# A change to a kernel

A Trainium2 kernel in raw Bass. Each change is traced through the code before it is run; then its result is given, and at the end why.

## The inputs

From the reference program:

~~~python
kernel_name = 'mk_conv_preact_d1_conv_nchw384_946706'
_drawn_inputs = setup_inputs
def setup_inputs(seed: int = 0):
    np.random.seed(seed)
    _w = jnp.asarray
    def _rec_inputs():
        import jax
        import jax.numpy as jnp
        _gk = jax.random.key(seed)
        x = -4.65e-05 + 0.9999 * jax.random.normal(jax.random.fold_in(_gk, 1), (32, 384, 64, 64), jnp.float32)
        return x
    x = _rec_inputs()
    def _L0_conv_setup():
        import jax, jax.numpy as jnp
        from jax import lax
        import numpy as np
        H, W = (64, 64)
        K = 5
        SIGMA = 0.5
        CHAN_PER_POS = 8
        INIT_STRIDE = 16
        BATCH = 32
        def _num_offsets(h, w, s):
            ny = (h - s) // s * 2 + 1
            nx = (w - s) // s * 2 + 1
            return (ny, nx, ny * nx - 1)
        def _displace(x, off_int):
            _, _, _, h, w = x.shape
            def shift_one(xp, dxy):
                dx, dy = (dxy[0], dxy[1])
                ys = jnp.arange(h) - dy
                xs = jnp.arange(w) - dx
                ym = (ys >= 0) & (ys < h)
                xm = (xs >= 0) & (xs < w)
                ysc = jnp.clip(ys, 0, h - 1)
                xsc = jnp.clip(xs, 0, w - 1)
                out = xp[:, :, ysc][:, :, :, xsc]
                return out * (ym[:, None] & xm[None, :]).astype(xp.dtype)
            return jax.vmap(shift_one, in_axes=(1, 0), out_axes=1)(x, off_int)
        key = jax.random.key(seed)
        k1, k2 = jax.random.split(key)
        ny, nx, npos = _num_offsets(H, W, INIT_STRIDE)
        C = npos * CHAN_PER_POS
        x = jax.random.normal(k1, (BATCH, C, H, W), dtype=jnp.float32)
        offs = []
        for ih in range(-(ny // 2), ny // 2 + 1):
            for iw in range(-(nx // 2), nx // 2 + 1):
                if ih == 0 and iw == 0:
                    continue
                offs.append([iw * INIT_STRIDE, ih * INIT_STRIDE])
        offset = jnp.asarray(np.array(offs, dtype=np.float32))
        offset = offset + jax.random.uniform(k2, offset.shape, dtype=jnp.float32, minval=-0.4, maxval=0.4)
        return {'x': x, 'offset': offset}
    _L0_conv_all = _L0_conv_setup()
    _L0_conv_in = {k: v for k, v in _L0_conv_all.items() if k in ('offset', )}
    del _L0_conv_all
    return {
        "x": x,
        "L0_conv_offset": _L0_conv_in["offset"],
    }
def setup_inputs(seed=0):
    import zlib
    import numpy as np
    out = dict(_drawn_inputs(seed))
    spreads = {}
    factors = {}
    for name, (base, spread) in spreads.items():
        noise = np.random.default_rng([zlib.crc32(name.encode()), seed]).standard_normal(out[name].shape)
        drawn = base * np.exp(spread * noise) if base else spread * noise
        out[name] = jnp.asarray(drawn.astype(out[name].dtype))
    for name, factor in factors.items():
        out[name] = (out[name] * factor).astype(out[name].dtype)
    return out
~~~

## The kernel

This version passes the check below. Parts that the changes do not touch are left out, as marked.

~~~python
import concourse.bass as bass
from concourse import mybir
from contextlib import ExitStack
F32 = mybir.dt.float32
I32 = mybir.dt.int32
ALU = mybir.AluOpType
ACT = mybir.ActivationFunctionType
AX = mybir.AxisListType
BATCH, CH, HW = 32, 384, 64
P = 128
POSITIONS = 48
B = 2
LANES = 4
R = 4
BLOCKS = HW // R
SUPER = 24
NSUPER = CH // SUPER
Q = SUPER // LANES
POS = 3
QP = Q // POS
GROUPS = 2
QG = Q // GROUPS
ROW = R * HW
STEP = Q * ROW
HALF = QG * ROW
CHUNK = 2 * ROW
CHUNKS = QG
STEPS = BATCH // B
# ... lines 29 to 39 stand in the diff
ROUND = 12582912.0
FAR = 200.0
OUT = 1024.0
def displaced_conv(nc: bass.Bass, x: bass.AP, offset: bass.AP, out: bass.AP):
    def tiled(a):
        return a.rearrange("(m b) (s q a) (h r) w -> m b s (a h) q (r w)", b=B, s=NSUPER, q=Q, a=LANES, r=R)
    x_t, out_t = tiled(x), tiled(out)
    off_row = offset.rearrange("(o p) k -> o (p k)", o=1)
    with ExitStack() as ctx:
        def sb(name, shape, dt=F32):
            return ctx.enter_context(nc.sbuf_tensor(name, shape, dt))
        def sem(name):
# ... lines 52 to 70 stand in the diff
        lane_i = sb("lane_i", [P, 1], I32)
        lane = sb("lane", [P, 1])
        half_lane = sb("half_lane", [P, 1])
        low_a = sb("low_a", [P, 1])
# ... lines 75 to 82 left out
        src_i = sb("src_i", [P, R], I32)
# ... lines 84 to 91 left out
        idle = sb("idle", [P, P])
# ... lines 93 to 102 left out
        place = sb("place", [P, POSITIONS, KINDS])
        t_int = sb("t_int", [P, POS, KINDS, HW])
        t_full = sb("t_full", [P, POS, KINDS, HW])
        t_isq = sb("t_isq", [P, POS, KINDS, HW])
        t_fsq = sb("t_fsq", [P, POS, KINDS, HW])
# ... lines 108 to 114 stand in the diff
        bn_done = sem("bn_done")
        summands_free = sem("summands_free")
        copied = sem("copied")
        first_summands = sem("first_summands")
        summands_ready = sem("summands_ready")
        stat_summed = sem("stat_summed")
        first_sums = sem("first_sums")
        sums_ready = sem("sums_ready")
        small = sem("small")
        coef_ready = sem("coef_ready")
        norm0_ready = sem("norm0_ready")
        norm1_ready = sem("norm1_ready")
        norm1_free = sem("norm1_free")
        rows2_free = sem("rows2_free")
        y_done = sem("y_done")
        y_ready = sem("y_ready")
        last_lane_ready = sem("last_lane_ready")
        x_started = sem("x_started")
        x_done = sem("x_done")
        x2_ready = sem("x2_ready")
        result0_ready = sem("result0_ready")
        result1_ready = sem("result1_ready")
# ... lines 137 to 148 left out
        made = sem("made")
        mats_ready = [sem(f"mats{k}_ready") for k in range(POS)]
        half0_ready = sem("half0_ready")
        ax_ready = sem("ax_ready")
# ... lines 153 to 166 stand in the diff
            superblock(NSUPER - 1, tail=True)
        nc_engine = [None]
        @block.sync
        def _(sync):
# ... lines 171 to 174 left out
            for s in range(SLOTS):
                if s == FIRST:
                    sync.wait_ge(y_done, 3)
                load(0, s)
            with sync.Fori(1, NSUPER) as c:
# ... lines 180 to 182 left out
            for s in range(SLOTS):
                sync.wait_ge(stored[s], 16 * B * NSUPER)
        @block.gpsimd
        def _(pool):
            nc_engine[0] = pool
            for a in range(LANES):
                rows = slice(32 * a, 32 * a + 32)
                pool.iota(lane_i[rows], pattern=[[0, 1]], base=0, channel_multiplier=1).then_inc(lanes_made, 1)
                pool.iota(src_i[rows, 0:R], pattern=[[1, R]], base=0, channel_multiplier=R // B).then_inc(lanes_made, 1)
                pool.iota(src_col_i[rows], pattern=[[0, 1]], base=32 * (a % 2), channel_multiplier=1).then_inc(lanes_made, 1)
            for a in range(LANES):
                rows = slice(32 * a, 32 * a + 32)
                pool.iota(grid_i[rows, 0:R, :], pattern=[[1, R], [-1, R], [-R, BLOCKS]], base=int(OUT),
                          channel_multiplier=R // B).then_inc(consts, 1)
# ... lines 197 to 199 left out
            pool.wait_ge(consts, 2 * LANES)
            pool.iota(column_i[:], pattern=[[0, P // B], [1, B]], base=0, channel_multiplier=0).then_inc(consts, 1)
            pool.wait_ge(consts, 2 * LANES + 1)
# ... lines 203 to 205 left out
            pool.wait_ge(consts, 2 * LANES + 3)
            pool.tensor_scalar(ones[:].rearrange("p (n b) -> p n b", b=B), column[:], image[:, 0:1],
                               1.0 / (CHUNKS * P // B), ALU.is_equal, ALU.mult).then_inc(filled, 1)
            pool.tensor_scalar(grid[:, 0:R], grid[:, 0:R], back[:, 0:1], 0.0, ALU.add, ALU.add).then_inc(consts, 1)
            pool.wait_ge(consts, 2 * LANES + 4)
            pool.wait_ge(filled, FILLS)
            def whole_distances(c):
                pool.wait_ge(shifts, 1)
                pool.tensor_tensor(t_int[:], grid[:, None, :, :].to_broadcast([P, POS, KINDS, HW]),
                                   place[:, bass.ds(POS * c, POS), :].unsqueeze(3).to_broadcast([P, POS, KINDS, HW]),
                                   ALU.add).then_inc(dist_ready, 1)
            def full_distances(c):
                pool.wait_ge(fractions, 2)
                pool.wait_ge(dist_ready, 2 * c + 1)
                pool.tensor_tensor(t_full[:], t_int[:],
                                   sub5[:, bass.ds(POS * c, POS), :].unsqueeze(3).to_broadcast([P, POS, KINDS, HW]),
                                   ALU.add).then_inc(dist_ready, 1)
            def fill_rows(c):
                pool.wait_ge(made, c + 1)
                if c is not 0:
                    pool.wait_ge(y_done, STEPS * c)
                pool.sem_inc(rows2_free, 1)
                for part in range(B):
                    filled_k = pool.tensor_scalar(ay[:, POS - 1].rearrange("p r (m b) -> p (r m) b", b=B)[:, :, part],
                                                  t_msk[:, POS - 1, 0:R].rearrange("p r m -> p (r m)"),
                                                  same[:, part:part + 1], 0.0, ALU.mult, ALU.add)
                filled_k.then_inc(mats_ready[POS - 1], STEPS)
            def column_matrices(c):
                pool.wait_ge(made, c + 1)
                if c is not 0:
                    pool.wait_ge(x_done, ADDS * STEPS * c)
# ... lines 237 to 287 stand in the diff
                                   rstd[:, cv, col:col + 1], bias[:, cv, col:col + 1],
# ... lines 289 to 326 stand in the diff
            n = [0]
            def own(ins):
                n[0] += 1
                ins.then_inc(prep, 1)
# ... lines 331 to 334 left out
            def shift_and_fraction():
                for k in range(TAPS):
                    own(dve.memset(tap_at[:, k:k + 1], float(k - TAPS // 2)))
                own(dve.memset(mhalf[:, :], -0.5))
                dve.wait_ge(lanes_made, IOTAS)
                own(nc.vector.tensor_copy(lane[:], lane_i[:]))
                own(nc.vector.tensor_copy(src[:, 0:R], src_i[:]))
                own(nc.vector.tensor_copy(src[:, R:KINDS], src_col_i[:]))
# ... lines 343 to 357 left out
                nc.vector.engine_nop().then_inc(filled, 1)
# ... lines 359 to 369 left out
                nc.vector.engine_nop().then_inc(taps_sq, 1)
# ... lines 371 to 381 left out
                nc.vector.engine_nop().then_inc(shifts, 1)
            def whole_distances(c):
                nc.vector.tensor_tensor(t_int[:], grid[:, None, :, :].to_broadcast([P, POS, KINDS, HW]),
                                        place[:, bass.ds(POS * c, POS), :].unsqueeze(3).to_broadcast([P, POS, KINDS, HW]),
                                        ALU.add).then_inc(dist_ready, 1)
            def full_distances(c):
                dve.wait_ge(dist_ready, 2 * c + 1)
                nc.vector.tensor_tensor(t_full[:], t_int[:],
                                        sub5[:, bass.ds(POS * c, POS), :].unsqueeze(3).to_broadcast([P, POS, KINDS, HW]),
                                        ALU.add).then_inc(dist_ready, 1)
# ... lines 392 to 395 left out
            def all_gains():
# ... lines 397 to 399 left out
                own(nc.vector.tensor_tensor(gain[:], tap_inv[:, :, 0], tap_inv[:, :, 1], ALU.mult))
                settle()
            def values(c):
                dve.wait_ge(exp_ready, c + 1)
                if c is not 0:
                    dve.wait_ge(ax_ready, STEPS * c)
                    for k in range(POS):
                        dve.wait_ge(mats_ready[k], STEPS * c)
                nc.vector.scalar_tensor_tensor(out=t_msk[:].rearrange("p a k w -> p (a k w)"),
                                               in0=t_isq[:].rearrange("p a k w -> p (a k w)"), scalar=4.0,
                                               in1=t_exp[:].rearrange("p a k w -> p (a k w)"),
                                               op0=ALU.is_le, op1=ALU.mult).then_inc(made, 1)
            def fill_image(c):
                dve.wait_ge(made, c + 1)
# ... lines 414 to 504 stand in the diff
            act.wait_ge(consts, 2 * LANES)
            nc.scalar.activation(idle[:], grid_i[:, 0:2, :].rearrange("p k w -> p (k w)"), ACT.Square,
                                 scale=0.7317).then_inc(idle_made, 1)
            act.wait_ge(taps_sq, 1)
            for k in range(TAPS):
                nc.scalar.activation(tap_sq[:, k], sub[:].rearrange("p n k -> p (n k)"), ACT.Square,
                                     bias=tap_at[:, k:k + 1]).then_inc(taps_sq, 1)
            nc.scalar.activation(sub5[:, :, 0:R], sub[:, :, 1:2].to_broadcast([P, POSITIONS, R]),
                                 ACT.Copy).then_inc(fractions, 1)
            nc.scalar.activation(sub5[:, :, R:KINDS], sub[:, :, 0:1], ACT.Copy).then_inc(fractions, 1)
            act.wait_ge(taps_sq, 1 + TAPS)
            nc.scalar.activation(tap_e[:], tap_sq[:], ACT.Exp, scale=-2.0).then_inc(taps_exp, 1)
            def square(c, part):
                source, target = ((t_int, t_isq), (t_full, t_fsq))[part]
                act.wait_ge(dist_ready, 2 * c + part + 1)
                nc.scalar.activation(target[:], source[:], ACT.Square).then_inc(sq_ready, 1)
            def exponential(c):
                act.wait_ge(sq_ready, 2 * c + 2)
                nc.scalar.activation(t_exp[:], t_fsq[:], ACT.Exp, scale=-2.0).then_inc(exp_ready, 1)
            def fill_rows(c, k):
                act.wait_ge(made, c + 1)
                for part in range(1 - k, B):
                    filled_k = nc.scalar.activation(ay[:, k].rearrange("p r (m b) -> p (r m) b", b=B)[:, :, part],
# ... lines 528 to 610 stand in the diff
                    for a in range(LANES):
                        rows = slice(32 * a, 32 * a + 32)
                        last = nc.tensor.matmul(ps[:, v, a, P * k:P * (k + 1)], norm[rows, v, r, P * k:P * (k + 1)],
# ... lines 614 to 682 stand in the diff
    import concourse.bacc as _bacc
    from concourse import mybir as _mybir
    from concourse.bass_utils import run_bass_kernel_spmd as _run
# ... lines 686 to 695 left out
~~~

## The check

Each version is built for the chip and then run in the instruction-level simulator with its race detector on. The run must end, and the outputs must be finite and agree with the reference within bounds. A version can fail by a data race, a semaphore race, a deadlock, NaN or inf, wrong values, a read of memory that it has not written, or a refusal by the build. The simulator fills memory that was never written with NaN and refuses most reads of bytes that still belong to an earlier tile.

## Change 1, to the kernel above

~~~diff
--- before.py
+++ after.py
@@ -29,11 +29,10 @@
 TOTAL = NSUPER * STEPS
 SLOTS = 16
 PAIR = 2
-LEAD = 2
-AHEAD = PAIR * (LEAD + 2)
-RING = 4
+QUAD = 4
+ROUNDS = STEPS // QUAD
+AHEAD = QUAD + 1
 FIRST = 12
-BEHIND = 2
 KINDS = R + 1
 TAPS = 5
 EPS = 1e-5
@@ -52,19 +51,19 @@
             return ctx.enter_context(nc.semaphore(name))
         xin = sb("xin", [P, SLOTS, Q, ROW])
         norm = sb("norm", [P, 2, R, Q * HW])
-        y = sb("y", [P, 2, POS, R, LANES, 32])
-        x2 = sb("x2", [P, 2, QP, ROW])
-        stats = sb("stats", [P, RING, PAIR, CHUNKS, 3 * GROUPS])
-        summands = sb("summands", [P, PAIR, CHUNKS, 3 * GROUPS])
-        both = sb("both", [P, 2, PAIR * GROUPS, 3])
-        mean_sq = sb("mean_sq", [P, 2, PAIR * GROUPS])
-        minus_mean = sb("minus_mean", [P, 2, PAIR * GROUPS])
-        inner = sb("inner", [P, 2, PAIR * GROUPS])
-        spread = sb("spread", [P, 2, PAIR * GROUPS])
-        var = sb("var", [P, 2, PAIR * GROUPS])
-        rstd = sb("rstd", [P, 2, PAIR * GROUPS])
-        bias = sb("bias", [P, 2, PAIR * GROUPS])
-        mhalf = sb("mhalf", [P, PAIR * GROUPS])
+        y = sb("y", [P, QUAD, POS, R, LANES, 32])
+        x2 = sb("x2", [P, QUAD, QP, ROW])
+        stats = sb("stats", [P, 2, QUAD, CHUNKS, 3 * GROUPS])
+        summands = sb("summands", [P, QUAD, CHUNKS, 3 * GROUPS])
+        both = sb("both", [P, 2, QUAD * GROUPS, 3])
+        mean_sq = sb("mean_sq", [P, 2, QUAD * GROUPS])
+        minus_mean = sb("minus_mean", [P, 2, QUAD * GROUPS])
+        inner = sb("inner", [P, 2, QUAD * GROUPS])
+        spread = sb("spread", [P, 2, QUAD * GROUPS])
+        var = sb("var", [P, 2, QUAD * GROUPS])
+        rstd = sb("rstd", [P, 2, QUAD * GROUPS])
+        bias = sb("bias", [P, 2, QUAD * GROUPS])
+        mhalf = sb("mhalf", [P, QUAD * GROUPS])
         ones = sb("ones", [P, P])
         ay = sb("ay", [P, POS, R, P])
         ax = sb("ax", [P, POS, HW])
@@ -108,7 +107,8 @@
         t_exp = sb("t_exp", [P, POS, KINDS, HW])
         t_msk = sb("t_msk", [P, POS, KINDS, HW])
         ps = ctx.enter_context(nc.psum_tensor("ps", [P, 2, LANES, 512], F32))
-        SUMS = slice(POS * P, POS * P + PAIR * GROUPS * 9)
+        FIRST_SUMS = slice(POS * P, POS * P + PAIR * GROUPS * 9)
+        SUMS = slice(POS * P, POS * P + QUAD * GROUPS * 9)
         loaded = [sem(f"loaded{i}") for i in range(SLOTS)]
         stored = [sem(f"stored{i}") for i in range(SLOTS)]
         off_loaded = sem("off_loaded")
@@ -153,14 +153,13 @@
         block = ctx.enter_context(nc.Block())
         SMALLS = 6
         ADDS = 2
-        PAIRS = TOTAL // PAIR
-        SPARE = 1
+        SPARE = 2
         IOTAS = 3 * LANES
         FILLS = 2
-        def run(step):
+        def run(one_round):
             def superblock(c, head=False, tail=False):
-                for s in range(STEPS):
-                    step(c, s, head, tail)
+                for g in range(ROUNDS):
+                    one_round(c, g, head and g == 0, tail and g == ROUNDS - 1)
             superblock(0, head=True)
             with nc_engine[0].Fori(1, NSUPER - 1) as c:
                 superblock(c)
@@ -237,51 +236,62 @@
                 pool.tensor_tensor(ax[:], t_msk[:, :, R, :],
                                    gain[:, bass.ds(POS * c, POS)].unsqueeze(2).to_broadcast([P, POS, HW]),
                                    ALU.mult).then_inc(ax_ready, STEPS)
-            def make_summands(pair, j, early=False):
-                pool.wait_ge(bn_done, PAIR * CHUNKS * (pair + 1))
-                if pair is not 0:
-                    pool.wait_ge(stat_summed, pair)
+            def make_summands(quad, v, early=None):
+                part = slice(0, QUAD) if early is None else slice(PAIR * early, PAIR * (early + 1))
+                if early is None:
+                    pool.wait_ge(bn_done, QUAD * CHUNKS * (quad + 1))
+                    pool.wait_ge(stat_summed, 2 * quad)
+                    number = quad + 2
+                else:
+                    pool.wait_ge(bn_done, PAIR * CHUNKS * (early + 1))
+                    number = early + 1
                 pool.sem_inc(summands_free, 1)
-                source = stats[:, j].rearrange("p t n (g f) -> p (t n g) f", f=3)
-                target = summands[:].rearrange("p t n (g f) -> p (t n g) f", f=3)
+                source = stats[:, v, part].rearrange("p t n (g f) -> p (t n g) f", f=3)
+                target = summands[:, part].rearrange("p t n (g f) -> p (t n g) f", f=3)
                 pool.tensor_scalar(target[:, :, 1:3], source[:, :, 1:3], 1.0, 0.0, ALU.mult, ALU.add).then_inc(copied, 1)
-                pool.wait_ge(copied, pair + 1)
+                pool.wait_ge(copied, number)
                 ready = pool.tensor_tensor(target[:, :, 0:1], source[:, :, 1:2], source[:, :, 1:2], ALU.mult)
-                if early:
+                if early is None:
+                    ready.then_inc(summands_ready, QUAD)
+                else:
                     ready.then_inc(first_summands, 1)
+            def coefficients(quad, v, early=None, used=True):
+                part = slice(0, QUAD * GROUPS)
+                if early is None:
+                    pool.wait_ge(sums_ready, QUAD * quad)
+                    if used:
+                        pool.wait_ge(norm0_ready, QUAD * (quad - 1))
+                        pool.wait_ge(norm1_ready, QUAD * (quad - 1))
+                    number = quad + 1
                 else:
-                    ready.then_inc(summands_ready, PAIR)
-            def coefficients(pair, v, early=False, used=True):
-                mean = both[:, v, :, 1]
-                if early:
-                    pool.wait_ge(first_sums, pair + 1)
-                else:
-                    pool.wait_ge(sums_ready, PAIR * (pair - 1))
-                if used:
-                    pool.wait_ge(norm0_ready, PAIR * (pair - 1))
-                    pool.wait_ge(norm1_ready, PAIR * (pair - 1))
-                pool.tensor_tensor(mean_sq[:, v], mean, mean, ALU.mult).then_inc(small, 1)
-                pool.tensor_scalar(minus_mean[:, v], mean, -1.0, 0.0, ALU.mult, ALU.add).then_inc(small, 1)
-                pool.tensor_scalar(inner[:, v], both[:, v, :, 2], 2.0 / CHUNK, EPS, ALU.mult,
+                    part = slice(PAIR * GROUPS * early, PAIR * GROUPS * (early + 1))
+                    pool.wait_ge(first_sums, early + 1)
+                    number = early
+                mean = both[:, v, part, 1]
+                pool.tensor_tensor(mean_sq[:, v, part], mean, mean, ALU.mult).then_inc(small, 1)
+                pool.tensor_scalar(minus_mean[:, v, part], mean, -1.0, 0.0, ALU.mult, ALU.add).then_inc(small, 1)
+                pool.tensor_scalar(inner[:, v, part], both[:, v, part, 2], 2.0 / CHUNK, EPS, ALU.mult,
                                    ALU.add).then_inc(small, 1)
-                pool.wait_ge(small, SMALLS * pair + 3)
-                pool.tensor_tensor(spread[:, v], inner[:, v], both[:, v, :, 0], ALU.add).then_inc(small, 1)
-                pool.wait_ge(small, SMALLS * pair + 4)
-                pool.tensor_tensor(var[:, v], spread[:, v], mean_sq[:, v], ALU.subtract).then_inc(small, 1)
-                pool.wait_ge(small, SMALLS * pair + 5)
-                pool.tensor_tensor(rstd[:, v], var[:, v], mhalf[:, :], ALU.pow).then_inc(small, 1)
-                pool.wait_ge(small, SMALLS * pair + 6)
-                pool.tensor_tensor(bias[:, v], minus_mean[:, v], rstd[:, v], ALU.mult).then_inc(coef_ready, 1)
+                pool.wait_ge(small, SMALLS * number + 3)
+                pool.tensor_tensor(spread[:, v, part], inner[:, v, part], both[:, v, part, 0], ALU.add).then_inc(small, 1)
+                pool.wait_ge(small, SMALLS * number + 4)
+                pool.tensor_tensor(var[:, v, part], spread[:, v, part], mean_sq[:, v, part],
+                                   ALU.subtract).then_inc(small, 1)
+                pool.wait_ge(small, SMALLS * number + 5)
+                pool.tensor_tensor(rstd[:, v, part], var[:, v, part], mhalf[:, part], ALU.pow).then_inc(small, 1)
+                pool.wait_ge(small, SMALLS * number + 6)
+                pool.tensor_tensor(bias[:, v, part], minus_mean[:, v, part], rstd[:, v, part],
+                                   ALU.mult).then_inc(coef_ready, 1)
             def add_third(t, s):
                 pool.wait_ge(x2_ready, t + 1 + SPARE)
                 at = xin[:, s, 4:6, :]
-                pool.tensor_tensor(at, x2[:, s % 2], at, ALU.add).then_inc(result0_ready, 1)
-            def normalise(t, s, pair, first=False):
-                pool.wait_ge(coef_ready, pair + 1)
-                if not first:
+                pool.tensor_tensor(at, x2[:, s % QUAD], at, ALU.add).then_inc(result0_ready, 1)
+            def normalise(t, s, quad, first=False):
+                pool.wait_ge(coef_ready, (s // PAIR + 1) if first else quad + 2)
+                if not (first and s < 2):
                     pool.wait_ge(y_done, t - 1)
                 pool.sem_inc(norm1_free, 1)
-                cv, col = s // PAIR % 2, GROUPS * (s % PAIR) + 1
+                cv, col = s // QUAD % 2, GROUPS * (s % QUAD) + 1
                 cols = slice(QG * HW, 2 * QG * HW)
                 pool.tensor_scalar(norm[:, s % 2, :, cols].rearrange("p r (q w) -> p q r w", w=HW),
                                    xin[:, s, QG:].rearrange("p q (r w) -> p q r w", w=HW),
@@ -289,38 +299,41 @@
                                    ALU.mult, ALU.add).then_inc(norm1_ready, 1)
             whole_distances(0)
             full_distances(0)
-            make_summands(0, 0, early=True)
-            coefficients(0, 0, early=True, used=False)
-            for s in range(PAIR):
-                normalise(s, s, 0, first=True)
-                if s == 0:
-                    fill_rows(0)
-            make_summands(1, 1, early=True)
+            make_summands(0, 0, early=0)
+            coefficients(0, 0, early=0)
+            normalise(0, 0, 0, first=True)
+            fill_rows(0)
+            normalise(1, 1, 0, first=True)
+            make_summands(0, 0, early=1)
             column_matrices(0)
-            make_summands(2, 2)
-            coefficients(1, 1, early=True, used=False)
-            def step(c, s, head, tail):
-                t, p = STEPS * c + s, STEPS // PAIR * c + s // PAIR
-                if not (tail and s + PAIR >= STEPS):
-                    normalise(t + PAIR, (s + PAIR) % STEPS, STEPS // PAIR * c + (s + PAIR) // PAIR)
-                if s % PAIR == 1:
-                    if not (tail and s // PAIR + LEAD + 1 >= STEPS // PAIR):
-                        make_summands(p + LEAD + 1, (s // PAIR + LEAD + 1) % RING)
-                    else:
-                        pool.engine_nop().then_inc(summands_ready, PAIR)
-                border = s == STEPS - 1 and not tail
-                if border:
-                    fill_rows(c + 1)
-                    add_third(t - 1, s - 1)
-                if s % PAIR == 1:
-                    if not (tail and s // PAIR + LEAD >= STEPS // PAIR):
-                        coefficients(p + LEAD, (s // PAIR + LEAD) % 2)
-                    if border:
-                        column_matrices(c + 1)
-                    if not border:
-                        add_third(t - 1, s - 1)
-                    add_third(t, s)
-            run(step)
+            coefficients(0, 0, early=1)
+            def one_round(c, g, first, last):
+                t, s, quad = STEPS * c + QUAD * g, QUAD * g, ROUNDS * c + g
+                if not first:
+                    add_third(t - 2, (s - 2) % STEPS)
+                normalise(t + 2, s + 2, quad, first)
+                if not first:
+                    add_third(t - 1, (s - 1) % STEPS)
+                if g == 0 and not first:
+                    column_matrices(c)
+                normalise(t + 3, s + 3, quad, first)
+                if last:
+                    pool.engine_nop().then_inc(summands_ready, QUAD)
+                else:
+                    make_summands(quad + 1, (g + 1) % 2)
+                    if first:
+                        pool.sem_inc(summands_ready, 2)
+                    coefficients(quad + 1, (g + 1) % 2, used=not first)
+                    normalise(t + 4, (s + 4) % STEPS, quad + 1)
+                    if g == ROUNDS - 1:
+                        fill_rows(c + 1)
+                    normalise(t + 5, (s + 5) % STEPS, quad + 1)
+                add_third(t, s)
+                add_third(t + 1, s + 1)
+                if last:
+                    add_third(t + 2, s + 2)
+                    add_third(t + 3, s + 3)
+            run(one_round)
         @block.vector
         def _(dve):
             nc_engine[0] = dve
@@ -414,91 +427,83 @@
                 nc.vector.tensor_scalar(ay[:, 0].rearrange("p r (m b) -> p (r m) b", b=B)[:, :, 0],
                                         t_msk[:, 0, 0:R].rearrange("p r m -> p (r m)"),
                                         same[:, 0:1], 0.0, ALU.mult, ALU.add).then_inc(half0_ready, STEPS)
-            def statistics(c, s, n, pair=None):
+            def statistics(c, s, n):
                 if n == 0:
                     dve.wait_ge(loaded[s], 16 * B * (c + 1))
-                if pair is not None:
-                    if isinstance(pair, int) and pair < RING + LEAD:
-                        dve.wait_ge(first_summands, pair - RING + 1)
-                    else:
-                        dve.wait_ge(summands_ready, PAIR * (pair - RING + 1 - LEAD))
-                nc.vector.bn_stats(stats[:, s // PAIR % RING, s % PAIR, n, :],
+                nc.vector.bn_stats(stats[:, s // QUAD % 2, s % QUAD, n, :],
                                    xin[:, s].rearrange("p (g q) f -> p q f g", g=GROUPS)[:, n]).then_inc(bn_done, 1)
-            def sums(pair, v, early=False, read=False, evicted=None):
+            def first_pair_sums(j):
+                dve.wait_ge(stat_summed, j + 1)
+                nc.vector.tensor_reduce(
+                    both[:, 0, PAIR * GROUPS * j:PAIR * GROUPS * (j + 1)].rearrange("p (t g) f -> p t (g f)", t=PAIR),
+                    ps[:, j, :, FIRST_SUMS].rearrange("p a (t n e) -> p t e a n", t=PAIR, n=CHUNKS),
+                    AX.XY, ALU.add).then_inc(first_sums, 1)
+            def sums(quad, v, evicted, read):
                 if read:
-                    dve.wait_ge(coef_ready, pair - 1)
-                dve.wait_ge(stat_summed, pair + 1)
-                if evicted is not None:
-                    dve.wait_ge(y_ready, evicted)
-                ready = nc.vector.tensor_reduce(
-                    both[:, v].rearrange("p (t g) f -> p t (g f)", t=PAIR),
-                    ps[:, pair if early else 0, :, SUMS].rearrange("p a (t n e) -> p t e a n", t=PAIR, n=CHUNKS),
-                    AX.XY, ALU.add)
-                if early:
-                    ready.then_inc(first_sums, 1)
-                else:
-                    ready.then_inc(sums_ready, PAIR)
+                    dve.wait_ge(coef_ready, quad)
+                dve.wait_ge(stat_summed, 2 * quad + 1)
+                dve.wait_ge(y_ready, evicted + 1 + SPARE)
+                nc.vector.tensor_reduce(
+                    both[:, v].rearrange("p (t g) f -> p t (g f)", t=QUAD),
+                    ps[:, 0, :, SUMS].rearrange("p a (t n e) -> p t e a n", t=QUAD, n=CHUNKS),
+                    AX.XY, ALU.add).then_inc(sums_ready, QUAD)
             def copy_last_lane(t):
                 dve.wait_ge(y_done, t + 1)
-                nc.vector.tensor_copy(y[:, 1].rearrange("p k r a m -> p a (k r) m")[:, LANES - 1],
+                nc.vector.tensor_copy(y[:, QUAD - 1].rearrange("p k r a m -> p a (k r) m")[:, LANES - 1],
                                       ps[:, 1, LANES - 1, 0:POS * P].rearrange("p (n m) -> p n m", m=32)
-                                      ).then_inc(last_lane_ready, PAIR)
+                                      ).then_inc(last_lane_ready, QUAD)
             def add_x(t, s):
                 dve.wait_ge(x_done, ADDS * t + 1)
                 at = xin[:, s, 0:4, :].rearrange("p (k h) f -> p h k f", h=QP)
                 nc.vector.tensor_tensor(at, ps[:, s % 2, 0:2].rearrange("p h (k f) -> p h k f", k=2), at,
                                         ALU.add).then_inc(result1_ready, 1)
-            def all_statistics(s):
+            def all_statistics(c, s):
                 for part in range(CHUNKS):
-                    statistics(0, s, part)
+                    statistics(c, s, part)
             shift_and_fraction()
             nc.vector.engine_nop().then_inc(x2_ready, SPARE)
-            all_statistics(0)
-            all_statistics(1)
+            nc.vector.engine_nop().then_inc(y_ready, SPARE)
+            all_statistics(0, 0)
+            all_statistics(0, 1)
             gain_sums()
-            sums(0, 0, early=True)
+            first_pair_sums(0)
             all_gains()
             values(0)
             fill_image(0)
-            all_statistics(2)
-            all_statistics(3)
-            def pair_statistics(c, s, p, reduced):
-                for f in (s, s + 1):
-                    for part in range(CHUNKS):
-                        if reduced and f > s and part == CHUNKS - 1:
-                            reduced()
-                        statistics(c + f // STEPS, f % STEPS, part, p if f == s and part == 0 else None)
-            pair_statistics(0, 4, None, None)
-            sums(1, 1, early=True)
+            all_statistics(0, 2)
+            all_statistics(0, 3)
+            all_statistics(0, 4)
+            first_pair_sums(1)
             nc.vector.engine_nop().then_inc(result1_ready, SPARE)
-            pair_statistics(0, 6, None, lambda: sums(LEAD, LEAD % 2, read=True, evicted=1))
-            def step(c, s, head, tail):
-                t, p = STEPS * c + s, STEPS // PAIR * c + s // PAIR
-                if s % PAIR == 0:
-                    copy_last_lane(t + 1)
-                    if s + PAIR == STEPS and not tail:
-                        fill_image(c + 1)
-                add_x(t, s)
-                if s % PAIR == 1:
-                    reduced = None
-                    if not (tail and s // PAIR + LEAD + 1 >= STEPS // PAIR):
-                        def reduced():
-                            if not tail:
-                                if s == 3:
-                                    whole_distances(c + 1)
-                                if s == 5:
-                                    full_distances(c + 1)
-                                if s == 11:
-                                    values(c + 1)
-                            sums(p + LEAD + 1, (s // PAIR + LEAD + 1) % 2, read=True, evicted=t + PAIR)
-                    else:
-                        nc.vector.engine_nop().then_inc(sums_ready, PAIR)
-                    if not (tail and s + AHEAD >= STEPS):
-                        pair_statistics(c, s - 1 + AHEAD, p + AHEAD // PAIR, reduced)
-                    elif reduced:
-                        reduced()
-            run(step)
-            nc.vector.engine_nop().then_inc(half0_ready, 1)
+            def one_round(c, g, first, last):
+                t, s, quad = STEPS * c + QUAD * g, QUAD * g, ROUNDS * c + g
+                group_follows = c is not NSUPER - 1
+                for f in range(s + AHEAD, s + AHEAD + QUAD):
+                    if f >= STEPS and not group_follows:
+                        continue
+                    if f % QUAD == 0:
+                        if first:
+                            dve.wait_ge(first_summands, 2)
+                        else:
+                            dve.wait_ge(summands_ready, QUAD * quad + 2)
+                    all_statistics(c + f // STEPS, f % STEPS)
+                if group_follows:
+                    if g == 0:
+                        whole_distances(c + 1)
+                    if g == 1:
+                        full_distances(c + 1)
+                    if g == 3:
+                        values(c + 1)
+                if last:
+                    nc.vector.engine_nop().then_inc(sums_ready, QUAD)
+                else:
+                    sums(quad + 1, (g + 1) % 2, t + 2, read=not first)
+                copy_last_lane(t + 3)
+                if g == ROUNDS - 1 and group_follows:
+                    fill_image(c + 1)
+                for j in range(QUAD):
+                    add_x(t + j, s + j)
+            run(one_round)
         @block.scalar
         def _(act):
             nc_engine[0] = act
@@ -528,83 +533,94 @@
                                                     t_msk[:, k, 0:R].rearrange("p r m -> p (r m)"), ACT.Identity,
                                                     scale=same[:, part:part + 1])
                 filled_k.then_inc(mats_ready[k], STEPS)
-            def normalise(t, s, pair, first):
-                act.wait_ge(coef_ready, pair + 1)
-                if not first:
+            def normalise(t, s, quad, first=False):
+                act.wait_ge(coef_ready, (s // PAIR + 1) if first else quad + 2)
+                if not (first and s < 2):
                     act.wait_ge(y_done, t - 1)
-                cv, col = s // PAIR % 2, GROUPS * (s % PAIR)
+                cv, col = s // QUAD % 2, GROUPS * (s % QUAD)
                 cols = slice(0, QG * HW)
                 nc.scalar.activation(norm[:, s % 2, :, cols].rearrange("p r (q w) -> p q r w", w=HW),
                                      xin[:, s, 0:QG].rearrange("p q (r w) -> p q r w", w=HW),
                                      ACT.Identity, bias=bias[:, cv, col:col + 1],
                                      scale=rstd[:, cv, col:col + 1]).then_inc(norm0_ready, 1)
-            def copy_y(t, v, first):
-                lanes = LANES - v
+            def copy_y(t, j, first):
+                lanes = LANES - j // (QUAD - 1)
                 act.wait_ge(y_done, t + 1)
                 if not first:
-                    act.wait_ge(x_done, ADDS * (t - 1))
-                nc.scalar.activation(y[:, v].rearrange("p k r a m -> p a (k r) m")[:, 0:lanes],
-                                     ps[:, v, 0:lanes, 0:POS * P].rearrange("p a (n m) -> p a n m", m=32),
+                    act.wait_ge(x_done, ADDS * (t - QUAD + 1))
+                nc.scalar.activation(y[:, j].rearrange("p k r a m -> p a (k r) m")[:, 0:lanes],
+                                     ps[:, j % 2, 0:lanes, 0:POS * P].rearrange("p a (n m) -> p a n m", m=32),
                                      ACT.Copy).then_inc(y_ready, 1)
             square(0, 0)
             square(0, 1)
             exponential(0)
             act.wait_ge(filled, FILLS)
             fill_rows(0, 0)
-            normalise(0, 0, 0, True)
+            normalise(0, 0, 0, first=True)
             fill_rows(0, 1)
-            normalise(1, 1, 0, True)
+            normalise(1, 1, 0, first=True)
             def copy_third(t, s, first=False):
                 act.wait_ge(x_done, ADDS * (t + 1))
                 if not first:
-                    act.wait_ge(result0_ready, t - 1)
-                nc.scalar.activation(x2[:, s % 2], ps[:, s % 2, 2:4, 0:ROW], ACT.Copy).then_inc(x2_ready, 1)
+                    act.wait_ge(result0_ready, t - QUAD + 1)
+                nc.scalar.activation(x2[:, s % QUAD], ps[:, s % 2, 2:4, 0:ROW], ACT.Copy).then_inc(x2_ready, 1)
             def store(c, s, t):
                 act.wait_ge(result0_ready, t + 1)
                 act.wait_ge(result1_ready, SPARE + t + 1)
                 for b in range(B):
                     act.dma_start(out_t[s, b, c], xin[b:P:B, s]).then_inc(stored[s], 16)
-            def step(c, s, head, tail):
-                t = STEPS * c + s
-                copy_y(t, s % 2, head and s <= 1)
-                border = s == STEPS - 1 and not tail
+            def one_round(c, g, first, last):
+                t, s, quad = STEPS * c + QUAD * g, QUAD * g, ROUNDS * c + g
+                group_follows = c is not NSUPER - 1
+                def store_of_last_round(j):
+                    if not first:
+                        store(c if g else c - 1, (s - QUAD + j) % STEPS, t - QUAD + j)
+                if group_follows:
+                    if g == 1:
+                        square(c + 1, 0)
+                    if g == 2:
+                        square(c + 1, 1)
+                    if g == 3:
+                        exponential(c + 1)
+                store_of_last_round(0)
+                copy_y(t, 0, first)
+                normalise(t + 2, s + 2, quad, first)
+                copy_y(t + 1, 1, first)
+                store_of_last_round(1)
+                normalise(t + 3, s + 3, quad, first)
+                copy_y(t + 2, 2, first)
+                store_of_last_round(2)
+                copy_y(t + 3, 3, first)
+                store_of_last_round(3)
+                border = g == ROUNDS - 1 and group_follows
                 if border:
                     fill_rows(c + 1, 0)
-                if s % PAIR == 1:
-                    copy_third(t - 1, s - 1, head and s == 1)
+                copy_third(t, s, first)
+                if not last:
+                    normalise(t + 4, (s + 4) % STEPS, quad + 1)
+                copy_third(t + 1, s + 1, first)
                 if border:
                     fill_rows(c + 1, 1)
-                    copy_third(t, s)
-                    normalise(t + PAIR, (s + PAIR) % STEPS, STEPS // PAIR * c + (s + PAIR) // PAIR, False)
-                if s >= BEHIND:
-                    store(c, s - BEHIND, t - BEHIND)
-                elif not head:
-                    store(c - 1, s - BEHIND + STEPS, t - BEHIND)
-                if not border and not (tail and s + PAIR >= STEPS):
-                    normalise(t + PAIR, (s + PAIR) % STEPS, STEPS // PAIR * c + (s + PAIR) // PAIR, False)
-                if s % PAIR == 1 and not border:
-                    copy_third(t, s, head and s == 1)
-                if not tail:
-                    if s == 5:
-                        square(c + 1, 0)
-                    if s == 7:
-                        square(c + 1, 1)
-                    if s == 9:
-                        exponential(c + 1)
-            run(step)
-            act.wait_ge(norm0_ready, TOTAL)
-            act.sem_inc(norm0_ready, 1)
-            act.wait_ge(mats_ready[0], TOTAL)
-            act.sem_inc(mats_ready[0], 1)
-            for s in range(STEPS - BEHIND, STEPS):
-                store(NSUPER - 1, s, TOTAL - STEPS + s)
+                copy_third(t + 2, s + 2, first)
+                if last:
+                    store(c, s, t)
+                else:
+                    normalise(t + 5, (s + 5) % STEPS, quad + 1)
+                copy_third(t + 3, s + 3, first)
+                if last:
+                    for j in range(1, QUAD):
+                        store(c, s + j, t + j)
+            run(one_round)
         @block.tensor
         def _(pe):
-            def sum_stats(v):
+            def sum_stats(v, early=None):
+                place, part = (SUMS, slice(0, QUAD)) if early is None else (FIRST_SUMS,
+                                                                           slice(PAIR * early, PAIR * (early + 1)))
                 for a in range(LANES):
                     rows = slice(32 * a, 32 * a + 32)
-                    last = nc.tensor.matmul(ps[:, v, a, SUMS], ones[rows, :],
-                                            summands[rows].rearrange("p t n s -> p (t n s)"), start=True, stop=True)
+                    last = nc.tensor.matmul(ps[:, v, a, place], ones[rows, :],
+                                            summands[rows, part].rearrange("p t n s -> p (t n s)"),
+                                            start=True, stop=True)
                 last.then_inc(stat_summed, 1)
             def y_product(k, v):
                 for r in range(R):
@@ -614,69 +630,95 @@
                                                 ay[rows, k, r, :], start=(r == 0), stop=(r == R - 1))
                 if k == POS - 1:
                     last.then_inc(y_done, 1)
-            def x_products(v):
+            def x_products(j):
+                v = j % 2
                 for k in range(POS):
                     for r in range(R):
                         for h, m in ((0, 0), (1, 0), (0, 1), (1, 1)):
                             rows, outs = slice(64 * h, 64 * h + 64), slice(64 * m, 64 * m + 64)
                             at = ROW * (k % 2) + HW * r
                             last = nc.tensor.matmul(ps[outs, v, 2 * (k // 2) + h, at:at + HW],
-                                                    y[rows, v, k, r].rearrange("p a m -> p (a m)")[:, outs], ax[rows, k],
+                                                    y[rows, j, k, r].rearrange("p a m -> p (a m)")[:, outs], ax[rows, k],
                                                     start=True, stop=True)
                     if k > 0:
                         last.then_inc(x_done, 1)
-            def begin_even(number):
+            def y_even(number, early=None):
                 pe.wait_ge(norm0_ready, number)
                 pe.wait_ge(half0_ready, number)
                 pe.wait_ge(mats_ready[0], number)
                 y_product(0, 0)
-            def two_steps(one):
-                two, three = pe.snap(one + 1), pe.snap(one + 2)
-                pe.wait_ge(norm1_ready, one)
-                pe.wait_ge(mats_ready[1], one)
+                if early is not None:
+                    pe.wait_ge(first_summands, early + 1)
+                    sum_stats(1, early)
+                pe.wait_ge(norm1_ready, number)
+                pe.wait_ge(mats_ready[1], number)
                 y_product(1, 0)
-                pe.wait_ge(summands_ready, one)
-                sum_stats(0)
-                pe.wait_ge(mats_ready[2], one)
+                pe.wait_ge(mats_ready[2], number)
                 y_product(2, 0)
+            def y_odd(number):
+                pe.wait_ge(norm0_ready, number)
+                y_product(0, 1)
+                pe.wait_ge(norm1_ready, number)
+                y_product(1, 1)
+                y_product(2, 1)
+            def first_stages(one, number):
+                after = pe.snap(number + 1)
                 pe.wait_ge(x2_ready, one)
                 pe.wait_ge(result1_ready, one)
-                pe.wait_ge(norm0_ready, two)
-                y_product(0, 1)
-                pe.wait_ge(norm1_ready, two)
-                y_product(1, 1)
-                y_product(2, 1)
+                pe.wait_ge(y_ready, number)
+                y_even(number)
+                pe.wait_ge(summands_ready, number)
+                sum_stats(0)
+                second = pe.snap(one + 1)
+                pe.wait_ge(x2_ready, second)
+                pe.wait_ge(result1_ready, second)
+                pe.wait_ge(y_ready, after)
+                y_odd(after)
+            def second_stages(one):
                 pe.wait_ge(ax_ready, one)
                 pe.wait_ge(sums_ready, one)
-                pe.wait_ge(y_ready, one)
+                pe.wait_ge(y_ready, pe.snap(one + 4))
                 pe.sem_inc(x_started, 1)
                 x_products(0)
                 pe.wait_ge(last_lane_ready, one)
-                pe.wait_ge(y_ready, two)
+                pe.wait_ge(y_ready, pe.snap(one + 5))
                 pe.sem_inc(x_started, 1)
                 x_products(1)
+                two = pe.snap(one + 2)
                 pe.wait_ge(x2_ready, two)
                 pe.wait_ge(result1_ready, two)
-                begin_even(three)
+                pe.sem_inc(x_started, 1)
+                x_products(2)
+                three = pe.snap(one + 3)
+                pe.wait_ge(x2_ready, three)
+                pe.wait_ge(result1_ready, three)
+                pe.sem_inc(x_started, 1)
+                x_products(3)
             def idle_products(passes, v):
                 with pe.Fori(0, passes):
                     for r in range(R):
                         for a in range(LANES):
                             rows = slice(32 * a, 32 * a + 32)
-                            nc.tensor.matmul(ps[:, v, a, POS * P + 36:512], idle[rows, :], idle[rows, 0:92],
+                            nc.tensor.matmul(ps[:, v, a, POS * P + 72:512], idle[rows, :], idle[rows, 0:56],
                                              start=True, stop=True)
             pe.wait_ge(idle_made, 1)
             idle_products(4, 1)
             pe.wait_ge(filled, FILLS)
             pe.wait_ge(first_summands, 1)
-            sum_stats(0)
+            sum_stats(0, 0)
             idle_products(3, 1)
             pe.wait_ge(first_sums, 1)
-            begin_even(1)
-            pe.wait_ge(first_summands, 2)
-            sum_stats(1)
-            with pe.Fori(1, TOTAL + 1, PAIR) as one:
-                two_steps(one)
+            y_even(1, early=1)
+            pe.wait_ge(first_sums, 2)
+            y_odd(2)
+            begin = pe.alloc_register("begin")
+            pe.reg_mov(begin, 1 + PAIR)
+            with pe.Fori(1, TOTAL + 1, QUAD) as one:
+                end = pe.snap(one + QUAD)
+                with pe.Fori(begin, end, PAIR) as number:
+                    first_stages(one, number)
+                pe.reg_mov(begin, end)
+                second_stages(one)
 _INS = ["x", "L0_conv_offset"]
 def kernel(**inputs):
     import numpy as _np
~~~

### Trace

1. The hunks in order.
 - Constants: LEAD, RING and BEHIND go; QUAD=4, ROUNDS=4, AHEAD=5.
 - Buffers: y and x2 get 4 slots; stats is [2, QUAD], and summands and the coefficient tiles are QUAD wide.
 - PSUM: FIRST_SUMS is columns 384:420, SUMS 384:456. SPARE becomes 2, and the loop runs rounds.
 - gpsimd: make_summands, coefficients, add_third, normalise and the round order.
 - vector: statistics, sums, first_pair_sums, the last-lane copy and the round order.
 - scalar: copy_y over 4 slots, copy_third, stores and the round order.
 - tensor: sum_stats, products by quad, an inner Fori over a register, idle columns 456:512.

2. Shapes. CHUNKS=QG=3 and 3*GROUPS=6, so a quad has 4*3*6=72 columns, 384+72=456 ≤ 512. Idle writes 56 columns from 456. A pair has 36 columns. `(t n e)` with t=4, n=3 gives e=6, matching (g f). The views agree.

3. Space. ROW=256. x2 grows by 2*2*256*4=4096 bytes; y grows by 2*3*4*128*4=12288 bytes. stats keeps 4*2=2*4 slots. Large known tiles: xin 16*6*256*4=98304; norm 2*4*384*4=12288; y 24576; x2 8192; ay 6144; t tiles six at 3*5*64*4=3840, 23040; ax 768; ones and idle 1024; stats 576, summands 288. That is about 175 KB, against about 208 KiB (212992). Left-out tiles (sub, tap_sq of 48*2*5 words, sub5, grid) are under 2 KiB each. The total cannot be formed exactly, but the margin looks ample.

4. Start of tensor. sum_stats(0,0) waits first_summands 1 and writes bank v=0 of each lane. `first_pair_sums(0)` waits stat_summed 1 and reads ps[:,0]; PE then waits first_sums 1 before y_even in v=0. Inside y_even, sum_stats(1,1) waits first_summands 2 and writes v=1. Does gpsimd reach early=1 before needing y? Its order is normalise 0 (coef_ready 1), fill_rows(0), normalise(1), summands early=1, waiting bn_done 12. Vector order: statistics 0,1, sums, values, fill_image, statistics 2,3,4, then first_pair_sums(1). bn_done reaches 12 without PE. y_odd(2) waits first_sums 2 and norm0 2, which scalar gives. No cycle.

5. Are summands overwritten early? Early=1 writes slots 2:4, different from slots 0:2 read by the first matmul. The full summands of quad 1 wait `stat_summed, 2*quad`=2, both early sums. make_summands(2) waits stat_summed 4. Sum increments: early 2, then first_stages twice per quad. Vector sums(1) waits 3 and make_summands(2) waits 4, after the second trip. Both trips re-sum the same data.

6. Inner loop count: begin=3, end=one+4=5 at one=1, so number is 3 only. Then begin=5: at one=5, end=9, number=5,7. Last trip one=381: number 381,383. With TOTAL=384, first_stages(one,number) at one=1 is called once, number=3, so stat_summed is 3 after the first round. Quad 2 sums come in outer trip one=5: numbers 5,7 give stat_summed 4,5. sums(2) waits 2*2+1=5, hence the second. sums(1) waits 3.

7. Question: does number run ahead of the stages rightly? Trip one=5 makes y for numbers 5,6 and 7,8, then x products t=4..7. In trip one=1 preamble y 1,2, loop 3,4, products t=0..3. Last trip: 381..384. Good.

8. summands_ready values. PE at number 3 waits 3. Gpsimd round 0: make_summands(1) gives 4, then sem_inc 2 gives 6. PE at 5 waits 5: passed by 6; at 7 waits 7, needing round 1's summands(2), +4=10. So the number=5 sum takes quad-1 summands, unless overwritten: make_summands(2) waits stat_summed 4, which is the number=5 sum. Then the number=7 sum has quad 2. sums(2) waits 5. At 9 waits 9: have 10; at 11 waits 11, needs 14. Vector's sum reads after the second. Consistent. The first-round sum_inc ordering by sem_inc on the queue: at 6 or 4, waits 3 and 5; the wait at 5 is met by the later inc. make_summands' tensor_tensor inc and the sem_inc may finish in either order: value 2 before 4 arrives does not satisfy 3, and 5 needs both. The wait at 3 needs the 4. The order cannot admit a false pass.

9. Vector in round quad waits `summands_ready, QUAD*quad+2` before overwriting stats slot. Round 0: f=5..8; f=8 goes to stats slot 0 and waits first_summands 2. Round 1 (quad=1): f=12, slot 1, holding quad 1, waits 6: summands(1) done. Good. Round 2: f=16 waits 10, summands(2). Good. bn_done: make_summands(1) waits 24 steps' worth, 8 steps*3; round 0 supplies steps 5..8. make_summands(2) waits 36, steps to 12 of round 1 (9..12). Good. In the last superblock all remain through 15 by g=2.

10. Vector sums(1): waits y_ready evicted+1+SPARE = 2+1+2=5, i.e. three copy_y done (t=0,1,2). It reads ps[:,0] SUMS. PE writes v=0 for t=0,2 and v=1 for t=1,3. copy_y(2) reads bank v=0 and scalar is done by then. PE next writes v=0 in x_products(0), which waits sums_ready one. Round 0: one=1 and sums(1) gives 4. one=5 waits 5, given by 8. Fine. copy_y(3), v=1, touches other banks.
 Could PE be in y_odd(number 4) on v=1? Yes, other banks. Does the scalar read ps v=0 lanes against PE sum writing the same bank? copy_y(2) waits y_done 3, and y_done is incremented by y_product(2), before sum_stats(0) in first_stages. `y_even(number)` finishes with last.then_inc(y_done), and then `pe.wait_ge(summands_ready, number)` and `sum_stats(0)` write ps[:,0,a,384:456], the bank that copy_y(2) reads for lanes 0..3.

11. Does anything hold the sum until copy_y is done? At number=3 PE passes y_ready 3 before y_even: SPARE 2 plus t=0's copy. summands_ready 3 comes from gpsimd's make_summands(1), after gpsimd's normalise(t+3), which waits y_done t+3-1... `normalise(t + 3, ...)` waits y_done (t+3)-1=2 only; nothing of copy_y(2). In round 0, x2_ready and result1_ready are also earlier. So copy_y(2) on scalar and sum_stats(0) on PE can overlap in bank v=0, all quadrants. The Trainium skill's PSUM page says two engines on the same bank and quadrant at once collide, disjoint columns included.

12. How did the old code treat this? There sum_stats(0) stood before `y_product(2, 0)`, with y_done incremented after it, so the copy could not start before the sum. The new order moves it behind. For number=7, summands_ready 7 waits on summands(2), which waits stat_summed 4 and bn_done 36; scalar's copy_y(6) starts at y_done 7, again unordered.

13. Indirect order checked for number=5: summands_ready is already 6, so sum_stats(0) issues directly after y_product(2,0), while copy_y(4) starts as soon as y_done 5 lands. The last product writes bank a=3; the sum then writes lanes 0 to 3. The copy reads all four lanes of v=0. The matmuls are 72 columns long, so the overlap is very likely in time too, though scalar's semaphore latency matters. Scalar waits also x_done for y slot reuse, ADDS*(4-3)=2, already met at that point. The columns are disjoint, so only a bank rule, not a byte test, catches it.

14. Remaining places. copy_y reuses y slot j after x_done 2(t-3): t-4's products done. Scalar orders copy_third after copy_y(3); x_products(2) waits x2_ready one+2=3, from copy_third(0). Gpsimd add_third(2),(3) are in the next round, while store waits result0_ready t+1: scalar's store(0) of round 0 is in round 1. copy_third(4) waits result0 1. Vector's add_x(2) feeds result1. No cycle is seen. Scalar at round 1 start: store(0) waits result0_ready 1, made in round 0. store(2) before copy_y(7) waits add_third(2), at round 1's start. Closed.

15. Forecast: values, counters and progress hold together; the single fault found is the sum matmul in ps bank v=0 after y_done, unordered with the scalar copy of the same bank. It occurs on every round, number=5 and onward with no intervening wait. A PSUM bank conflict is the expected first failure.

Verdict before the run: it fails with a data race (chance of passing: 22 in 100).

### Result

The version failed with a data race.

~~~text
PsumBankConflict: PSUM bank conflict (core 0): Activation READ(ps) and the earlier PE WRITE(ps) both use PSUM bank 0, partitions 0-31, and nothing orders them: the earlier instruction is PE instruction #265 and engine Activation is only synchronized with PE instructions through #264.
Prior Instruction I-2788 :  PE Matmult wait:S[summands_ready]>=R[PE_PE___fori_2725_i_snap_2728] out=[dt.float32@ps_set+384:[[4096, 128], [1, 72]]] in=[dt.float32@summands_set:[[72, 32], [1, 72]], dt.float32@ones_set:[[128, 32], [1, 128]]] start_tensor_calc=True stop_tensor_calc=True tile_size=(32, 128) tile_position=(0, 0) 
Current Instruction I-1691 : ACT Activation wait:S[y_done]>=3 out=[dt.float32@y_set+3072:[[6144, 128], [32, 4], [128, 12], [1, 32]]] in=[dt.float32@ps_set:[[4096, 128], [512, 4], [1, 384]], 0, 1, 0] func=ActivationFunctionType.Copy  update:S[y_ready]++1
~~~

## Trying a fix

Steps 10 to 12 found this fault. PE instruction #265 is the first `sum_stats(0)` matmul, at `ps_set+384`; the Activation is `copy_y(2)`, whose `y_done` >= 3 reaches only #264. One cure is to put the sum before the product that raises `y_done`. No other printed sum follows its bank's `y_done`.

~~~diff
--- before.py
+++ after.py
@@ -654,4 +654,7 @@
                 pe.wait_ge(mats_ready[1], number)
                 y_product(1, 0)
+                if early is None:
+                    pe.wait_ge(summands_ready, number)
+                    sum_stats(0)
                 pe.wait_ge(mats_ready[2], number)
                 y_product(2, 0)
@@ -668,6 +671,4 @@
                 pe.wait_ge(y_ready, number)
                 y_even(number)
-                pe.wait_ge(summands_ready, number)
-                sum_stats(0)
                 second = pe.snap(one + 1)
                 pe.wait_ge(x2_ready, second)
~~~

`y_done` now follows the sum, so `copy_y` starts after it; readers of the earlier bank contents are already awaited. `y_done` 3 now needs `summands_ready` 3, but Pool needs only `y_done` 2 and `bn_done` 24 first; later rounds repeat this, so no cycle appears. Counts and space stay unchanged. Risks remain in later code the first fault hid: the unordered `sem_inc(summands_ready, 2)`, and the rewritten register `begin`. Chance of passing: 71 in 100.

The patched version passed the check.

The run confirms the order of sum and copy; the patched version was not run on a chip. The patch cures the fault by going back to the old placement, and gives up only that part: `y_product(2, 0)` and the copy now wait for the sum. "Pool needs only `y_done` 2 and `bn_done` 24" is false: `make_summands(1, 1)` also waits for `stat_summed` 2. Both feared risks passed.

## Why change 1 failed

The Trainium skill's PSUM page forbids two engines in one bank and quadrant at once, disjoint columns included. Before the change, `sum_stats(0)` stood before `y_product(2, 0)`, so `y_done` covered it. A PSUM conflict on a chip gives an error status and wrong reads, so this version would go wrong on a chip when the two overlap (not run).

The trace in hindsight. Steps 10 and 11 decided it, naming the copy and the sum; step 12 found what had protected them. Four steps hold false words.
Step 4, "bn_done reaches 12 without PE": `first_pair_sums(0)` stands before statistics 2 and 3 and waits for `stat_summed` 1 from PE. The start still has no cycle.
Steps 6 and 7, "TOTAL=384" and last numbers 381 to 384: `NSUPER` is 384/24=16 and `STEPS` is 16, so `TOTAL` is 256, the last trip is one=253 and its numbers are 253 and 255, making y for 253 to 256. The loop structure they argue is unchanged.
Step 15, "number=5 and onward with no intervening wait": the failing pair is at number=3, and number=7 waits for `summands_ready` 7.
The failing run settles that two engines sharing a bank and quadrant, with nothing ordering them, are refused even at disjoint columns. Step 3 left its space total open over left-out tiles; the program did build. The patched version also bears out the counts of step 8 and step 14's finding of no cycle.

To carry over. When a matmul into a PSUM bank is moved past the instruction that signals the bank's readers, check that the matmul and the readers are still ordered wherever they share a bank and quadrant, even where the columns are disjoint: either the readers' semaphore is raised after the matmul, or the matmul waits until the readers are done.
